# A change to a kernel

A Trainium2 kernel in raw Bass. Each change is traced through the code before it is run; then its result is given, and at the end why.

## The inputs

The reference program's inputs, by name, type and shape:

~~~text
L0_attn_x: float32 [2, 1024, 128]
L0_attn_wq: float32 [128, 128]
L0_attn_bq: float32 [128]
L0_attn_wk: float32 [128, 128]
L0_attn_bk: float32 [128]
L0_attn_wv: float32 [128, 128]
L0_attn_bv: float32 [128]
L0_attn_wo: float32 [128, 128]
L0_attn_bo: float32 [128]
L0_ffn_w1_w: float32 [512, 128]
L0_ffn_w1_s: float32 [512]
L0_ffn_w2_w: float32 [512, 128]
L0_ffn_w2_s: float32 [512]
L0_ffn_h1_w: float32 [512, 512]
L0_ffn_h1_s: float32 [512]
L0_ffn_h2_w: float32 [512, 512]
L0_ffn_h2_s: float32 [512]
L0_ffn_w3_w: float32 [128, 512]
L0_ffn_w3_s: float32 [128]
~~~

## The kernel

This version passes the check below. Parts that the changes do not touch are left out, as marked.

~~~python
from contextlib import ExitStack
import concourse.bass as bass
from concourse import mybir
ALU = mybir.AluOpType
ACT = mybir.ActivationFunctionType
AX = mybir.AxisListType
F32 = mybir.dt.float32
F32R = mybir.dt.float32r
BF16 = mybir.dt.bfloat16
P = 128
B, L, D = 2, 1024, 128
H, DH = 16, 8
HID = 512
TOK = B * L
SCALE = 1.0 / H ** 0.5
EPS = 1e-5
C = 512
NC_ = TOK // C
HG = 4
NG = H // HG
G_ALL = B * NG
QC = L // C
ARENA = 16512
SLOT_BYTES = 16384
LATE_AT = ARENA + 6 * SLOT_BYTES + TOK * 4 + 3 * D * 4
U_ALL = G_ALL * QC
KT = L // P
PARTS = 3
HALVES = 2
ROWS = DH * HALVES * HALVES
GROUP = 64
MROWS = GROUP
TROWS = MROWS - PARTS
PAIR = HG // 2
QT = C // P
TURNS = HG * QT
LEAD = 10
RUN = 3
AHEAD = 2 * (TURNS + LEAD)
WHOLE = TURNS + LEAD - RUN
RUN_BEFORE = 2
PER = 4
STEPS = PER * KT
ITERS = U_ALL // PER
LOAD_INC = [16 * 8, 16 * 4]
STORE_INC = 16 * HALVES
MROW_INC = 32
MT = HID // P
TILES = C // P
FIRST_BANKS, LATE_BANKS = [7, 0, 6, 1], (4, 5)
MAX_BANK = 2
JOB_BANKS = [0, 1, 6, 7]
STEPS_ALL = U_ALL * KT
SCORES = U_ALL * KT * HG
RUN_COLS = C * RUN // HG
RUNS = (2 * U_ALL * TURNS - AHEAD + RUN - 1) // RUN
TAIL = (RUN * (RUNS + RUN_BEFORE)) // HG
GROUPS_ALL = RUNS + STEPS_ALL - (TAIL - 1)
TURN_AT = {min((2 * TURNS * (w + 1) - 1 - AHEAD) // RUN + 2, RUNS): w for w in range(1, U_ALL)}
def heads(n):
    return ((1, 0, 3, 2), (1, 3, 0, 2))[n // HG >= TAIL][n % HG]
def scores_of(g):
    if g < RUNS:
        return range(RUN * (g + RUN_BEFORE), RUN * (g + RUN_BEFORE + 1))
    k = g - RUNS + TAIL - 1
    return range((k + 1) * HG, min((k + 2) * HG, SCORES))
def turn_halves(g):
    return range(AHEAD + RUN * g, min(AHEAD + RUN * (g + 1), 2 * U_ALL * TURNS)) if g < RUNS else range(0)
def pieces_of(g):
    if g < 0:
        return []
    if g >= RUNS:
        k = g - RUNS + TAIL - 1
        return [(k, 0, C)]
    c0, c1 = RUN_COLS * g, RUN_COLS * (g + 1) if g < RUNS - 1 else (TAIL - 1) * C
    return [(k, max(c0 - k * C, 0), min(c1 - k * C, C)) for k in range(c0 // C, (c1 - 1) // C + 1)]
def unit_from(g):
    return next((k // KT for k, c0, _ in pieces_of(g) if c0 == 0 and k % KT == 0), None)
def unit_to(g):
    return next((k // KT for k, _, c1 in pieces_of(g) if c1 == C and k % KT == KT - 1), None)
def bank_plan():
    order, last, plan = FIRST_BANKS[:-1], {}, {}
    held = FIRST_BANKS[-1]
    def place(key):
        bank = order.pop(0)
        order.append(bank)
        plan[key] = bank, last.get(bank)
        last[bank] = key
    place(("max", 0))
    for g in range(-RUN_BEFORE, GROUPS_ALL):
        if g in TURN_AT and g < RUNS:
            place(("max", TURN_AT[g]))
        for n in scores_of(g):
            if n == TAIL * HG:
# ... lines 95 to 97 left out
        if g in TURN_AT and g >= RUNS:
            place(("max", TURN_AT[g]))
        w = unit_from(g)
        if w == 0:
# ... lines 102 to 109 left out
PLAN = bank_plan()
WO_BANK, X1T_BANK, INEXACT_BANK = [2, 3, 6, 7], [2, 3, 6, 7], 2
GATE_BANKS, GELU_BANK = [(0, 2, 6), (0, 2, 4)], 4
W3_BANK, BACK_BANK = [6, 6, 0, 6, 2], [7, 7, 1, 7, 3]
SLICE = {"w1": 0, "w2": 1, "h1": 2, "h2": 2 + MT, "w3": 2 + 2 * MT}
SLICES = 3 + 2 * MT
LATE = SLICES + TOK // P * D // HID
PIECE = LATE // (ITERS - 1)
FLAGGED, FOLDS = 8, 7
W_STEPS = range(0, 2 * SLICES, 2)
W_RUNS = [RUNS - 26 + 5 * n // 2 for n in range(SLICES)]
STAGES = [(name, 2 * b + c) for b in range(B) for name in ("gate", "h1", "h2") for c in range(2)]
SLOT = dict(zip(STAGES, (0, 1, 2, 3, 0, 1, 2, 3, 0, 1, 2, 3)))
GELUS = [s for s in STAGES if s[0] != "gate"]
RING = 4
MOVES = [(0, 0, 8), (1, 0, 6), (1, 6, 7), (1, 7, 8)]
MOVED = [16 * HG * ((u1 - u0 + QC - 1) // QC) for _, u0, u1 in MOVES]
PIECES = [(0, 0, 4), (1, 0, 4), (2, 0, 4), (3, 0, 2), (3, 2, 4)]
JOBS = [("k", 0), ("k", 1), ("q", 0), ("q", 1), ("k", 2), ("k", 3), ("q", 2), ("q", 3)]
EARLY = 4
WARM, FILL = 9, 6
def gate_bank(c, m):
    return GATE_BANKS[c // QC][(c % QC * MT + m) % 3]
def head_of(t):
    return 2 * (t % 2) + t % TURNS // (2 * QT), t % TURNS // 2 % QT
def build(nc, xT, wqT, wkT, wvT, woT, bq, bk, bv, bo, late,
          w1s, w2s, h1s, h2s, w3s, k_dram, q_dram, den_dram, out):
    with ExitStack() as ctx:
        def sb(name, shape, dt=F32):
            return ctx.enter_context(nc.sbuf_tensor(name, shape, dt))
        def sem(name):
            return ctx.enter_context(nc.semaphore(name))
# ... lines 142 to 172 left out
        gate, zT = (v_pad[:, :, :, :, :].rearrange("p s k h e -> p (s k h e)")[:, n * 2 * C:(n + 1) * 2 * C]
                    .rearrange("p (s c) -> p s c", s=2) for n in range(2))
        negmax = sb("negmax", [P, 2, 2, TURNS])
        negmin = sb("negmin", [P, 2, TURNS])
        zeros = sb("zeros", [P, TURNS])
        mrest = sb("mrest", [P, TURNS])
        mpart = sb("mpart", [P, 2, P], BF16)
        mT = sb("mT", [P, 2, P])
        x1 = v_sb[:, :, :, :].rearrange("p g k e -> p (g k e)").rearrange("p (t d) -> p t d", d=D)
        hf = sb("hf", [P, RING, C])
        def probs(k):
            if k >= TAIL:
                return probs_2[:, (k - TAIL) % 2]
            return hf if k % 3 == 2 else probs_2[:, k % 3]
        nonzero = hf[:, :, :].rearrange("p n c -> p (n c)").bitcast(BF16)\
            .rearrange("p (n c) -> p n c", c=HID)
        ones = sb("ones", [P, 1], BF16)
# ... lines 190 to 195 left out
        ps = ctx.enter_context(nc.psum_tensor("ps", [P, 8, C], F32))
        def turned(w):
            return ps[:, PLAN["max", w][0], :].bitcast(BF16)[:, 0:P]
        in_x = [sem(f"in_x{c}") for c in range(NC_)]
        in_k, in_q, in_v = sem("in_k"), sem("in_q"), sem("in_v")
# ... lines 201 to 221 left out
        max_taken = sem("max_taken")
        max_preset = sem("max_preset")
        max_ready = sem("max_ready")
        msplit_step = sem("msplit_step")
# ... lines 226 to 268 left out
        def half(t):
            return t.bitcast(F32R)
        def tile_before(stage, m):
            n = STAGES.index(stage)
            if n == 0:
                return []
            name, c = STAGES[n - 1]
            if name == "gate":
                return [(gate_ready, c * MT + m + 1)]
            return [(gelu_ready, GELUS.index((name, c)) * MT + m + 1)]
        block = ctx.enter_context(nc.Block())
        @block.sync
        def _(sp):
# ... lines 282 to 290 left out
            def store_k(b, j, g0, g1, done):
                rows = slice(g0 * HG * DH, g1 * HG * DH)
                sp.dma_start(k_dram[b * NG + g0:b * NG + g1, :, :, j].rearrange("g h d t -> (g h d) t"),
                             part["k"][j][rows, b * L:(b + 1) * L]).then_inc(done, 16)
            def store_q(c, i, g0, g1, done):
                b, qc = c // QC, c % QC
                rows = slice(g0 * HG * DH, g1 * HG * DH)
                sp.dma_start(q_dram[i, qc, b * NG + g0:b * NG + g1].rearrange("g h d j t -> (g h d) j t"),
                             part["q"][i][rows, c * C:(c + 1) * C].unsqueeze(1)
                             .broadcast_to([(g1 - g0) * HG * DH, HALVES, C])).then_inc(done, 16)
            def load_k(g, slot):
                for r in range(2):
                    for i in range(HALVES):
                        at = r * GROUP + i * HALVES * DH
                        src = k_dram[bass.ds(g, 1), r * PAIR:(r + 1) * PAIR].rearrange("o h d j t -> (o d j) h t")
                        sp.dma_start(kx[at:at + HALVES * DH, slot].bitcast(F32), src).then_inc(rows_in[slot][0], 16)
            def load_q(g, slot, qc):
                for r in range(2):
                    for i in range(HALVES):
                        at = r * GROUP + i * HALVES * DH
                        src = q_dram[i, qc, bass.ds(g, 1), r * PAIR:(r + 1) * PAIR]\
                            .rearrange("o h d j t -> (o d j) h t")
                        sp.dma_start(qx[at:at + HALVES * DH, slot, qc].bitcast(F32), src)\
                          .then_inc(rows_in[slot][qc], 16)
            def load_rows(g, slot):
                load_k(g, slot)
                load_q(g, slot, 0)
                load_q(g, slot, 1)
            def load_max(i, w):
                slot, qc = w // QC % 2, w % QC
                sp.wait_ge(max_copied, i * PER + w + 1)
                for r in range(2):
                    sp.dma_start(qx[r * GROUP + TROWS:r * GROUP + MROWS, slot, qc].bitcast(F32)
                                 .rearrange("i h t -> i (h t)"),
                                 mT[PARTS * TURNS // 2 * r:PARTS * TURNS // 2 * (r + 1), w % 2, :])\
                      .then_inc(mrow_in[w % 2], 16)
# ... lines 327 to 374 left out
            def gather(n):
                b, u0, u1 = MOVES[n]
                sp.wait_ge(unit_out, b * 8 + u1 + 1)
                for j in range(HG):
                    row = attn[32 * j + DH:32 * j + DH + 1, b * 8 + u0:b * 8 + u1, :]
                    sp.dma_start(den_c[n][32 * j:32 * j + 32, :],
                                 row.rearrange("o u c -> o (u c)").rearrange("o (x y) -> o x y", x=32))\
                      .then_inc(den_in[n], 16)
            def spread(n):
                b, u0, u1 = MOVES[n]
                sp.wait_ge(den_ready, n + 1)
                g0, g1 = u0 // QC, (u1 + QC - 1) // QC
                t0, t1 = (0, L) if u1 - u0 >= QC else (u0 % QC * C, u0 % QC * C + C)
                dram = den_dram[b, :, g0:g1, t0:t1]
                sp.dma_start(dram, den_c[n][:, :]).then_inc(den_out, 16)
                sp.wait_ge(den_out, 16 * n + 16)
                for g in range(g0, g1):
                    sp.dma_start(den[g * HG * DH:(g + 1) * HG * DH, b * L + t0:b * L + t1],
                                 dram[:, g - g0].unsqueeze(1).broadcast_to([HG, DH, t1 - t0]))\
                      .then_inc(den_back[n], 16)
            def move(n):
                b, u0, u1 = MOVES[n]
                sp.wait_ge(unit_out, b * 8 + u1 + 1)
                for g in range(u0 // QC, (u1 + QC - 1) // QC):
                    q0, q1 = max(u0, g * QC), min(u1, g * QC + QC)
                    for j in range(HG):
                        sp.dma_start(attn_c[(g * HG + j) * DH:(g * HG + j + 1) * DH,
                                            b * L + (q0 - g * QC) * C:b * L + (q1 - g * QC) * C],
                                     attn[32 * j:32 * j + DH, b * 8 + q0:b * 8 + q1, :]
                                     .rearrange("d u c -> d (u c)")).then_inc(moved[n], 16)
# ... lines 405 to 420 left out
            def store(n, c, t0, t1):
                sp.wait_ge(out_ready, n + 1)
                at = bass.ds(c * TILES + t0, t1 - t0)
                sp.dma_start(out_t[:, at, :], xres[:, at, :]).then_inc(out_in, 16)
# ... lines 425 to 428 left out
        def _(act):
            act.dma_start(wk_sb[:], wkT).then_inc(in_k, 16)
            act.dma_start(wq_sb[:], wqT).then_inc(in_q, 16)
            def warm(func):
                nc.scalar.activation(warmed[:], zeros[:, 0:1], func)
            act.wait_ge(zeros_set, 1)
            nc.scalar.activation(warmed[:], zeros[:, 0:1], ACT.Exp).then_inc(unit_out, 1)
            def bias(name):
                return (bq_sb if name == "q" else bk_sb)[:, 0:1]
            def store_q_first(i):
                act.dma_start(q_dram[i, 0, 0:1].rearrange("g h d j t -> (g h d) j t"),
                              part["q"][i][0:HG * DH, 0:C].unsqueeze(1).broadcast_to([HG * DH, HALVES, C]))\
                   .then_inc(q_first, 16)
# ... lines 442 to 467 left out
            def exp(n):
                act.wait_ge(scores, n + 1)
                nc.scalar.activation(probs(n // HG)[:, heads(n), :], ps[:, PLAN["score", n][0], :], ACT.Exp,
                                     scale=SCALE).then_inc(exp_done, 1)
            attn_flat = arena[1][:, 0:2 * U_ALL * C].bitcast(F32)
            def copy_max(w):
                act.wait_ge(max_turned, w + 1)
                nc.scalar.activation(mT[:, w % 2, :], turned(w), ACT.Copy).then_inc(max_copied, 1)
            def copy_unit(w):
                act.wait_ge(pv_done, (w + 1) * KT)
                nc.scalar.activation(attn_flat[:, w * C:(w + 1) * C], ps[:, PLAN["pv", w][0], :], ACT.Copy)\
                   .then_inc(unit_out, 1)
# ... lines 480 to 503 left out
            def silu(c, m):
                n = c * MT + m
                act.wait_ge(tile_mm, STAGES.index(("gate", c)) * MT + m + 1)
                if n >= 2:
                    act.wait_ge(gated, n - 1)
                nc.scalar.activation(gate[:, m % 2, :], ps[:, gate_bank(c, m), :], ACT.Silu,
                                     scale=s_sb["w1s"][:, m:m + 1]).then_inc(silu_done, 1)
            def round_gate(c, m):
                act.wait_ge(gated, c * MT + m + 1)
                nc.scalar.activation(half(hid[SLOT["gate", c]][:, 0, m, :]), hf[:, m % RING, :],
                                     ACT.Copy).then_inc(gate_high, 1)
            def gelu(name, c, m):
                act.wait_ge(tile_mm, STAGES.index((name, c)) * MT + m + 1)
                for done, count in tile_before((name, c), m):
                    act.wait_ge(done, count)
                bank, scale = ps[:, GELU_BANK + m % 2, :], s_sb[name + "s"][:, m:m + 1]
                nc.scalar.activation(hf[:, m % RING, :], bank, ACT.Gelu, scale=scale).then_inc(gelu_done, 1)
                nc.scalar.activation(half(hid[SLOT[name, c]][:, 0, m, :]), bank, ACT.Gelu, scale=scale)\
                  .then_inc(gelu_done, 1)
            def scale_out(n):
                c, t0, t1 = PIECES[n]
                act.wait_ge(w3_done, n + 1)
                if n >= 2:
                    act.wait_ge(w3_back, n - 1)
                nc.scalar.activation(zT[:, n % 2, 0:(t1 - t0) * P], ps[:, W3_BANK[n], 0:(t1 - t0) * P], ACT.Identity,
                                     scale=s3_sb[:, 0:1]).then_inc(w3_scaled, 1)
            def gate_chunk(c):
                for m in range(MT):
                    silu(c, m)
                    if (c, m) in ((1, MT - 1), (3, MT - 1)):
                        warm(ACT.Gelu)
                    if m % 2 == 1:
                        round_gate(c, m - 1)
            def gelu_chunk(name, c):
                for m in range(MT):
                    gelu(name, c, m)
            act.wait_ge(in_ffn, 80)
            gate_chunk(0)
            gate_chunk(1)
            for name in ("h1", "h2"):
                for c in (0, 1):
                    gelu_chunk(name, c)
            warm(ACT.Silu)
            scale_out(0)
            gate_chunk(2)
            gate_chunk(3)
            scale_out(1)
            for name in ("h1", "h2"):
                for c in (2, 3):
                    for m in range(MT):
                        gelu(name, c, m)
                        if (name, c, m) == ("h2", 3, 1):
                            scale_out(2)
            for n in range(3, len(PIECES)):
                scale_out(n)
        @block.gpsimd
        def _(pool):
            nc.gpsimd.memset(zeros[:], 0.0).then_inc(zeros_set, 1)
            nc.gpsimd.memset(ones[:], 1.0).then_inc(ones_set, 1)
            pool.wait_ge(ones_set, 1)
            for slot in range(2):
                for r in range(2):
                    at = slice(r * GROUP + ROWS, (r + 1) * GROUP)
                    nc.gpsimd.memset(kx[at, slot].bitcast(F32), 1.0).then_inc(ones_set, 1)
                    pool.wait_ge(ones_set, slot * 2 + r + 2)
            nc.gpsimd.memset(power[:], -0.5).then_inc(ones_set, 1)
            nc.gpsimd.memset(v_pad[:], 1.0).then_inc(ones_set, 1)
            nc.gpsimd.memset(mpart[:], 0.0).then_inc(ones_set, 1)
            pool.wait_ge(ones_set, 8)
            nc.gpsimd.memset(ident[:], 1.0).then_inc(ident_ready, 1)
            pool.wait_ge(ident_ready, 1)
            nc.gpsimd.affine_select(out=ident[:], in_=ident[:], compare_op=ALU.is_equal, fill=0.0, base=0,
                                    pattern=[[-1, P]], channel_multiplier=1).then_inc(ident_ready, 1)
            pool.wait_ge(ident_ready, 2)
            nc.gpsimd.tensor_copy(ident_bf[:], ident[:]).then_inc(ident_ready, 1)
            pool.wait_ge(ident_ready, 3)
            def stage_v(g, slot):
                nc.gpsimd.tensor_copy(
                    v_pad[:, slot, :, :, 0:DH],
                    v_sb[:, :, :, :].rearrange("p g k (h d) -> p (g k) h d", h=HG)[:, bass.ds(g * KT, KT), :, :]
                ).then_inc(v_staged, 1)
            def split_max(i, w):
                m, rest = (t.rearrange("p (r n) -> p r n", r=2) for t in (negmin[:, w % 2, :], mrest[:]))
                none = zeros[:, :].rearrange("p (r n) -> p r n", r=2)
                parts = mpart[:, w % 2, 0:PARTS * TURNS].rearrange("p (r i n) -> p i r n", r=2, i=PARTS)
                done = i * (3 * PER) + 3 * w
                pool.wait_ge(max_ready, i * PER + w + 1)
                nc.gpsimd.tensor_tensor(parts[:, 0], m, none, ALU.add).then_inc(msplit_step, 1)
                pool.wait_ge(msplit_step, done + 1)
                nc.gpsimd.tensor_tensor(rest, m, parts[:, 0], ALU.subtract).then_inc(msplit_step, 1)
                pool.wait_ge(msplit_step, done + 2)
                nc.gpsimd.tensor_tensor(parts[:, 1], rest, none, ALU.add).then_inc(msplit_step, 1)
                pool.wait_ge(msplit_step, done + 3)
                nc.gpsimd.tensor_tensor(parts[:, 2], rest, parts[:, 1], ALU.subtract).then_inc(max_split, 1)
            pool.wait_ge(v_ready, 2)
            stage_v(0, 0)
            stage_v(1, 1)
            for n, (name, c) in enumerate(JOBS[EARLY:]):
                at = slice(c * C, (c + 1) * C)
                pool.wait_ge(split_high, EARLY + n + 1)
                nc.gpsimd.tensor_tensor(part[name][1][:, at], proj[:, n, :], part[name][0][:, at],
                                        ALU.subtract).then_inc(split_late, 1)
            split_max(0, 0)
            pool.wait_ge(v_ready, NC_)
            def left_w(n):
                pool.wait_ge(w_rounded, n + 1)
                nc.gpsimd.tensor_tensor(half(w_low[:, n, :]), w_sb[:, n, :], w_high[:, n, :],
                                        ALU.subtract).then_inc(w_left, 1)
            with pool.Fori(0, ITERS - 1) as i:
                split_max(i, 1)
                split_max(i, 2)
                pool.wait_ge(pv_done, i * STEPS + STEPS // 2)
                stage_v(i * 2 + 2, 0)
                split_max(i, 3)
                split_max(i, 4)
                pool.wait_ge(pv_done, i * STEPS + STEPS)
                stage_v(i * 2 + 3, 1)
            def rstds(n, slot, k):
                pool.wait_ge(var_ready, n + 1)
                nc.gpsimd.tensor_scalar(veps[:, slot, 0:k], mv[:, slot, 0:k, 1], EPS, None, ALU.add)\
                  .then_inc(pow_step, 1)
                pool.wait_ge(pow_step, n + 1)
                nc.gpsimd.tensor_tensor(rstd[:, slot, 0:k], veps[:, slot, 0:k], power[:, 0:k], ALU.pow)\
                  .then_inc(rstd_ready, 1)
            def left_gate(c):
                dst = hid[SLOT["gate", c]]
                for m in range(MT):
                    pool.wait_ge((gate_high, gate_high_odd)[m % 2], (c * MT + m) // 2 + 1)
                    if m % 2 == 1:
                        pool.wait_ge(gated, c * MT + m + 1)
                    nc.gpsimd.tensor_tensor(half(dst[:, 1, m, :]), hf[:, m % RING, :], dst[:, 0, m, :],
                                            ALU.subtract).then_inc(gate_ready, 1)
            for k in range(STEPS):
                if k % KT == 3 and k // KT + 1 < PER:
                    split_max(ITERS - 1, k // KT + 1)
                if k in W_STEPS:
                    left_w(W_STEPS.index(k))
                if k == KT:
                    pool.wait_ge(in_mid, 32)
                    nc.gpsimd.tensor_tensor(xres[:], xres[:],
                                            bo_bc[:, :].unsqueeze(1).broadcast_to([P, TOK // P, D]),
                                            ALU.add).then_inc(xres_ready, 1)
            for c in (0, 1):
                rstds(c, c % 2, TILES)
            left_gate(0)
            left_gate(1)
            rstds(2, 0, TILES)
            rstds(3, 1, TILES)
            left_gate(2)
            left_gate(3)
            rstds(NC_, 0, TILES)
            for n in range(1, len(PIECES)):
                c, t0, t1 = PIECES[n]
                rstds(n + NC_, n % 2, t1 - t0)
        @block.vector
        def _(dve):
            def split(n):
                name, c = JOBS[n]
                at = slice(c * C, (c + 1) * C)
                dve.wait_ge(split_high, n + 1)
                nc.vector.scalar_tensor_tensor(
                    out=part[name][1][:, at].bitcast(F32R), in0=ps[:, JOB_BANKS[n % 4], :],
                    scalar=(bq_sb if name == "q" else bk_sb)[:, 0:1], in1=part[name][0][:, at],
                    op0=ALU.add, op1=ALU.subtract).then_inc(split_low, 1)
            def no_rows(slot):
                for r in range(2):
                    at = slice(r * GROUP + ROWS, (r + 1) * GROUP)
                    nc.vector.memset(qx[at, slot].bitcast(F32), 0.0).then_inc(rows_set, 1)
            nc.vector.memset(hf[:, 0, 0:C // 2], 0.0).then_inc(warm_set, 1)
            no_rows(0)
            dve.wait_ge(in_bk, 16)
            dve.wait_ge(in_bq, 16)
            for n in range(EARLY):
                split(n)
            dve.wait_ge(in_v, 32)
            for c in range(NC_):
                dve.wait_ge(v_proj, c + 1)
                b, k0 = c // (NC_ // B), (c % (NC_ // B)) * TILES
                nc.vector.tensor_tensor(
                    v_sb[:, b * NG:(b + 1) * NG, k0:k0 + TILES, :],
                    ps[:, MAX_BANK + c, :].rearrange("p (t g e) -> p g t e", t=TILES, g=NG),
                    bv_bc[:, :].rearrange("p (g e) -> p g e", g=NG).unsqueeze(2)
                    .broadcast_to([P, NG, TILES, HG * DH]),
                    ALU.add).then_inc(v_ready, 1)
            no_rows(1)
            def turn(t):
                dve.wait_ge(max_scores, 2 * t + 2)
                bank = MAX_BANK + 2 * (t % 2)
                h, q = head_of(t)
                nc.vector.tensor_reduce(negmax[:, t // TURNS % 2, 0, h * QT + q:h * QT + q + 1],
                                        ps[:, bank:bank + 2, :], AX.XY, ALU.max, negate=True)\
                  .then_inc(max_taken, 2)
            def turn_half(i, m):
                dve.wait_ge(max_scores, i * (2 * PER * TURNS) + m + 1)
                t = m // 2
                h, q = head_of(t % (PER * TURNS) + PER * TURNS)
                nc.vector.tensor_reduce(negmax[:, t // TURNS % 2, m % 2, h * QT + q:h * QT + q + 1],
                                        ps[:, MAX_BANK + m % 4, :], AX.X, ALU.max, negate=True)\
                  .then_inc(max_taken, 1)
            def larger(i, w):
                dve.wait_ge(max_taken, i * (2 * PER * TURNS) + (w + 1) * 2 * TURNS)
                if w > 0:
                    dve.wait_ge(max_split, i * PER + w)
                nc.vector.tensor_tensor(negmin[:, w % 2, :], negmax[:, w % 2, 0, :], negmax[:, w % 2, 1, :],
                                        ALU.min).then_inc(max_ready, 1)
            nc.vector.memset(negmax[:, :, 1, :], 3.0e38).then_inc(max_preset, 1)
            for t in range(WHOLE):
                turn(t)
                if t == TURNS - 1:
                    dve.wait_ge(max_preset, 1)
                    larger(0, 0)
            def turn_halves_from(i, m0, m1):
                for m in range(m0, m1):
                    turn_half(i, m)
                    if m % (2 * TURNS) == 0:
                        larger(i, m // (2 * TURNS) - 1)
            with dve.Fori(0, ITERS - 1) as i:
                turn_halves_from(i, 2 * WHOLE, 2 * WHOLE + 2 * PER * TURNS)
            def invert(n):
                dve.wait_ge(den_in[n], 64)
                nc.vector.reciprocal(den_c[n][:], den_c[n][:]).then_inc(den_ready, 1)
            def norm(c):
                if c == 0:
                    dve.wait_ge(den_back[0], 16 * NG)
                    dve.wait_ge(moved[0], MOVED[0])
                if c == QC:
                    dve.wait_ge(den_back[1], 16 * (NG - 1))
                    dve.wait_ge(moved[1], MOVED[1])
                if c >= QC:
                    dve.wait_ge(den_back[c], 16)
                    dve.wait_ge(moved[c], MOVED[c])
                at = slice(c * C, (c + 1) * C)
                nc.vector.tensor_tensor(attn_c[:, at], attn_c[:, at], den[:, at], ALU.mult)\
                  .then_inc(chunk_normed, 1)
            def flag(n0, n1, at, done):
                dve.wait_ge(w_left, n1)
                nc.vector.tensor_scalar(nonzero[:, at:at + n1 - n0, :], w_low[:, n0:n1, :], 0.0, None,
                                        ALU.not_equal).then_inc(flagged, 1)
                dve.wait_ge(flagged, done)
            def fold(n, done):
                nc.vector.tensor_tensor(nonzero[:, 0:n, :], nonzero[:, 0:n, :], nonzero[:, n:2 * n, :],
                                        ALU.add).then_inc(flagged, 1)
                dve.wait_ge(flagged, done)
            def statistics(n, slot, psum, add):
                tiles = add.shape[1]
                zc = z[:, slot, 0:tiles]
                nc.vector.tensor_tensor(zc, psum.rearrange("p (t d) -> p t d", t=tiles), add, ALU.add)\
                  .then_inc(z_ready, 1)
                dve.wait_ge(z_ready, n + 1)
                for t in range(tiles):
                    ins = nc.vector.bn_stats(stats[:, t, :], zc[:, t, :])
                ins.then_inc(stats_ready, 1)
                dve.wait_ge(stats_ready, n + 1)
                for t in range(tiles):
                    ins = nc.vector.bn_aggr(mv[:, slot, t, :], stats[:, t, :])
                ins.then_inc(var_ready, 1)
            def normalize(n, slot, dst):
                dve.wait_ge(rstd_ready, n + 1)
                for t in range(dst.shape[1]):
                    ins = nc.vector.tensor_scalar(dst[:, t, :], z[:, slot, t, :], mv[:, slot, t, 0:1],
                                                  rstd[:, slot, t:t + 1], ALU.subtract, ALU.mult)
                return ins
            def first_stats(c):
                dve.wait_ge(wo_done, c + 1)
                if c == 0:
                    dve.wait_ge(xres_ready, 1)
                statistics(c, c % 2, ps[:, WO_BANK[c], :], xres[:, c * TILES:(c + 1) * TILES, :])
            def first_apply(c):
                if c == 0:
                    dve.wait_ge(v_staged, G_ALL)
                normalize(c, c % 2, x1[:, c * TILES:(c + 1) * TILES, :]).then_inc(x1_ready, 1)
            def split_x1(c):
                bank = ps[:, X1T_BANK[c], :]
                dve.wait_ge(x1_turned, c + 1)
                if c >= 2:
                    dve.wait_ge(tile_mm, (STAGES.index(("gate", c - 2)) + 1) * MT)
                nc.vector.tensor_copy(half(x1T[:, c % 2, 0, :]), bank).then_inc(x1_split, 1)
                dve.wait_ge(x1_split, 2 * c + 1)
                nc.vector.tensor_tensor(half(x1T[:, c % 2, 1, :]), bank, x1T[:, c % 2, 0, :], ALU.subtract)\
                  .then_inc(x1_split, 1)
            def gate_tile_out(out, c, m):
                return nc.vector.scalar_tensor_tensor(
                    out=out, in0=ps[:, gate_bank(c, m) + 1, :], scalar=s_sb["w2s"][:, m:m + 1],
                    in1=gate[:, m % 2, :], op0=ALU.mult, op1=ALU.mult)
            def gate_tile(c, m):
                n = c * MT + m
                dve.wait_ge(silu_done, n + 1)
                for done, count in tile_before(("gate", c), m):
                    dve.wait_ge(done, count)
                if m % 2 == 1:
                    gate_tile_out(half(hid[SLOT["gate", c]][:, 0, m, :]), c, m).then_inc(gate_high_odd, 1)
                gate_tile_out(hf[:, m % RING, :], c, m).then_inc(gated, 1)
            def left_gelu(name, c, m):
                n, dst = GELUS.index((name, c)) * MT + m, hid[SLOT[name, c]]
                dve.wait_ge(gelu_done, 2 * n + 2)
                nc.vector.tensor_tensor(half(dst[:, 1, m, :]), hf[:, m % RING, :], dst[:, 0, m, :],
                                        ALU.subtract).then_inc(gelu_ready, 1)
            turn_halves_from(ITERS - 1, 2 * WHOLE, 2 * WHOLE + 4 * KT)
            invert(0)
            turn_halves_from(ITERS - 1, 2 * WHOLE + 4 * KT, 2 * PER * TURNS)
            larger(ITERS - 1, PER - 1)
            dve.wait_ge(max_split, U_ALL)
            norm(0)
            norm(1)
            first_stats(0)
            first_stats(1)
            invert(1)
            first_apply(0)
            first_apply(1)
            flag(0, FLAGGED, 0, 1)
            fold(4, 2)
            split_x1(0)
            split_x1(1)
            fold(2, 3)
            fold(1, 4)
            flag(FLAGGED, SLICES, 1, 5)
            fold(2, 6)
            fold(1, 7)
            dve.wait_ge(counted, 1)
            nc.vector.tensor_reduce(any_more[:], ps[0:1, INEXACT_BANK, :], AX.X, ALU.max)\
              .then_inc(flagged, 1)
            dve.wait_ge(flagged, FOLDS + 1)
            nc.vector.tensor_scalar(inexact[:], any_more[:], 0.0, None, ALU.is_gt).then_inc(inexact_set, 1)
            invert(2)
            dve.wait_ge(in_ffn, 80)
            for m in range(MT):
                gate_tile(0, m)
            invert(3)
            gate_tile(1, 0)
            gate_tile(1, 1)
            gate_tile(1, 2)
            gate_tile(1, 3)
            norm(2)
            for m in range(MT):
                left_gelu("h1", 0, m)
                if m == 2:
                    first_stats(2)
            norm(3)
            first_apply(2)
            for m in range(MT):
                left_gelu("h1", 1, m)
                if m == 2:
                    first_stats(3)
            first_apply(3)
            for m in range(MT):
                left_gelu("h2", 0, m)
                if m == 0:
                    split_x1(2)
            for m in range(MT):
                left_gelu("h2", 1, m)
                if m == 0:
                    split_x1(3)
            def last_stats(n):
                c, t0, t1 = PIECES[n]
                dve.wait_ge(w3_back, n + 1)
                statistics(n + NC_, n % 2, ps[:, BACK_BANK[n], 0:(t1 - t0) * P],
                           x1[:, c * TILES + t0:c * TILES + t1, :])
            def last_apply(n):
                c, t0, t1 = PIECES[n]
                normalize(n + NC_, n % 2, xres[:, c * TILES + t0:c * TILES + t1, :]).then_inc(out_ready, 1)
            for c in (2, 3):
                for m in range(MT):
                    gate_tile(c, m)
            last_stats(0)
            for m in range(MT):
                left_gelu("h1", 2, m)
                if m == 2:
                    last_stats(1)
            last_apply(0)
            for stage in (("h1", 3), ("h2", 2), ("h2", 3)):
                for m in range(MT):
                    if (stage, m) == (("h1", 3), 1):
                        last_apply(1)
                    if (stage, m) == (("h2", 3), 2):
                        last_stats(2)
                    left_gelu(*stage, m)
            last_apply(2)
            last_stats(3)
            dve.wait_ge(out_ready, 3)
            last_stats(4)
            last_apply(3)
            last_apply(4)
        @block.tensor
        def _(pe):
            def busy(n, bank, cols=C):
                for _ in range(n):
                    nc.tensor.matmul(ps[:, bank, 0:cols], nonzero[:, 0, 0:P], nonzero[:, 0, 0:cols],
                                     start=True, stop=True)
            def job(n):
                name, c = JOBS[n]
                pe.wait_ge(in_x[c], 16)
                if n >= EARLY:
                    pe.wait_ge(split_low, n - EARLY + 1)
                nc.tensor.matmul(ps[:, JOB_BANKS[n % 4], :], (wq_sb if name == "q" else wk_sb)[:],
                                 xT_sb[:, c * C:(c + 1) * C], start=True, stop=True).then_inc(job_done, 1)
            pe.wait_ge(warm_set, 1)
            busy(WARM, FIRST_BANKS[0])
            pe.wait_ge(in_k, 16)
            job(0)
            job(1)
            pe.wait_ge(in_q, 16)
            job(2)
            job(3)
            pe.wait_ge(in_v, 32)
            for c in range(NC_):
                pe.wait_ge(in_x[c], 16)
                for t in range(TILES):
# ... lines 911 to 931 left out
            def bank_free(prior):
                if prior is None:
                    return
                kind, n = prior
                if kind == "max":
                    pe.wait_ge(max_copied, n + 1)
                elif kind == "score":
                    pe.wait_ge(exp_done, n + 1)
                elif kind == "unit":
                    pe.wait_ge(unit_out, n + 2)
                else:
                    pe.wait_ge(max_taken, n)
            def turn_max(w):
                pe.wait_ge(max_split, w + 1)
                bank_free(PLAN["max", w][1])
                nc.tensor.transpose(turned(w), mpart[:, w % 2, :], ident_bf[:])\
                  .then_inc(max_turned, 1)
            def score(n):
                w, kt, h = n // (KT * HG), n // HG % KT, heads(n)
                slot, qc = w // QC % 2, w % QC
                bank, prior = PLAN["score", n]
                bank_free(prior)
                if n % (KT * HG) == 0:
                    pe.wait_ge(mrow_in[w % 2], (w // 2 + 1) * MROW_INC)
                at = slice(h // PAIR * GROUP, h // PAIR * GROUP + MROWS)
                nc.tensor.matmul(ps[:, bank, :], kx[at, slot, h % PAIR, kt * P:(kt + 1) * P],
                                 qx[at, slot, qc, h % PAIR, :], start=True, stop=True)\
                  .then_inc(scores, 1)
# ... lines 960 to 1003 left out
            def turn_x1(c):
                pe.wait_ge(x1_ready, c + 1)
                for t in range(TILES):
                    ins = nc.tensor.transpose(ps[:, X1T_BANK[c], t * P:(t + 1) * P],
                                              x1[:, c * TILES + t, :], ident[:])
                ins.then_inc(x1_turned, 1)
            def count():
                pe.wait_ge(flagged, FOLDS)
                pe.wait_ge(x1_split, 1)
                nc.tensor.matmul(ps[0:1, INEXACT_BANK, :], ones[:], nonzero[:, 0, :],
                                 start=True, stop=True).then_inc(counted, 1)
            BEHIND = {STEPS - 11: (out_proj, 0), STEPS - 10: (out_proj, 1),
# ... lines 1016 to 1035 left out
                def product(n, a, j, k, start, stop):
                    stationary, moving = operands(n, a, j, k)
                    return nc.tensor.matmul(dsts[n], half(stationary), half(moving), start=start, stop=stop)
# ... lines 1039 to 1052 left out
            def weight(a, n, cols):
                return (w_high, w_low)[a][:, n, cols]
# ... lines 1055 to 1076 left out
                def operands(_, a, j, k):
                    if m == 0 and a == 0 and j == 0:
                        if name == "h1":
                            pe.wait_ge(gate_ready, c * MT + k + 1)
                        else:
                            pe.wait_ge(gelu_ready, GELUS.index(before) * MT + k + 1)
                    return weight(a, SLICE[name] + k, cols), src[:, j, k, :]
# ... lines 1084 to 1093 left out
                def operands(n, a, j, k):
                    _, t0, t1 = PIECES[pieces[n]]
                    tile = GELUS.index(("h2", c)) * MT + k
                    if n == 0 and a == 0 and j == 0:
                        pe.wait_ge(gelu_done, 2 * tile + 2)
                    if n == 0 and j == 1 and (a == 0 or k == MT - 1):
                        pe.wait_ge(gelu_ready, tile + 1)
                    return weight(a, SLICE["w3"], slice(k * D, (k + 1) * D)), src[:, j, k, t0 * P:t1 * P]
                product_sums([ps[:, W3_BANK[n], 0:(PIECES[n][2] - PIECES[n][1]) * P] for n in pieces], MT, operands,
                             w3_done)
            def w3_turn_back(n):
                c, t0, t1 = PIECES[n]
                pe.wait_ge(w3_scaled, n + 1)
                if n in (1, 3):
                    pe.wait_ge(z_ready, NC_ + (1 if n == 1 else 2))
                for t in range(t1 - t0):
                    at = slice(t * P, (t + 1) * P)
                    ins = nc.tensor.transpose(ps[:, BACK_BANK[n], at], zT[:, n % 2, at], ident[:])
                ins.then_inc(w3_back, 1)
            AFTER = {("h1", 0, 1): (out_proj, 2), ("h1", 1, 1): (out_proj, 3),
# ... lines 1114 to 1130 left out
def kernel(L0_attn_x, L0_attn_wq, L0_attn_bq, L0_attn_wk, L0_attn_bk, L0_attn_wv, L0_attn_bv,
# ... lines 1132 to 1136 left out
    def columns(v, n):
        return np.ascontiguousarray(np.asarray(v).reshape(n, -1).T)
    def turned(w):
        return np.ascontiguousarray(np.asarray(w).T)
    def rows(a):
        return a.reshape(-1, P, a.shape[1]).transpose(1, 0, 2).reshape(P, -1)
# ... lines 1143 to 1157 left out
    args = {n: nc.dram_tensor(f"in_{n}", a.shape, F32, kind="ExternalInput").ap() for n, a in arrays.items()}
    k_dram = nc.dram_tensor("parts_k", (G_ALL, HG, DH, HALVES, L), F32, kind="Internal").ap()
    q_dram = nc.dram_tensor("parts_q", (HALVES, QC, G_ALL, HG, DH, HALVES, C), F32, kind="Internal").ap()
    den_dram = nc.dram_tensor("den", (B, HG, NG, L), F32, kind="Internal").ap()
    out = nc.dram_tensor("out", (TOK, D), F32, kind="ExternalOutput").ap()
# ... lines 1163 to 1166 left out
~~~

## The check

Each version is built for the chip and then run in the instruction-level simulator with its race detector on. The run must end, and the outputs must be finite and agree with the reference within bounds. A version can fail by a data race, a semaphore race, a deadlock, NaN or inf, wrong values, a read of memory that it has not written, or a refusal by the build. The simulator fills memory that was never written with NaN and refuses most reads of bytes that still belong to an earlier tile.

## Change 1, to the kernel above

~~~diff
--- before.py
+++ after.py
@@ -706,6 +706,7 @@
                     dve.wait_ge(max_split, i * PER + w)
                 nc.vector.tensor_tensor(negmin[:, w % 2, :], negmax[:, w % 2, 0, :], negmax[:, w % 2, 1, :],
                                         ALU.min).then_inc(max_ready, 1)
+            nc.vector.tensor_tensor_reduce(hf[:, 1, :], hf[:, 3, :], hf[:, 2, :], 1.0, -3.0e38, ALU.add, ALU.max, mrest[:, 0:1])
             nc.vector.memset(negmax[:, :, 1, :], 3.0e38).then_inc(max_preset, 1)
             for t in range(WHOLE):
                 turn(t)
~~~

### Trace

1. The diff has one hunk. On the vector queue, between the definition of `larger` and the `negmax` memset, it adds one `tensor_tensor_reduce`. The output is `hf[:, 1, :]`, the inputs are `hf[:, 3, :]` and `hf[:, 2, :]`, the scale is 1.0, the seed is -3.0e38, the ops are `ALU.add` and `ALU.max`, and the accumulator target is `mrest[:, 0:1]`. There is no wait and no increment. No PSUM bank, pool tag or loop index is touched.

2. Shapes and memory. `hf = sb("hf", [P, RING, C])` with RING = 4 and C = 512 is fp32, so slots 1, 2 and 3 are each [128, 512] and in range. `mrest` is [P, TURNS] with TURNS = 4 * 4 = 16, so `mrest[:, 0:1]` is [128, 1]. All operands are SBUF and start at partition 0, so the two SBUF inputs share a quadrant and the cross-quadrant hang does not apply. The Trainium skill does not give the argument list of this builder, so its acceptance stays open; the operands themselves break no rule that is stated.

3. Who writes `hf[:, 2, :]` and `hf[:, 3, :]` before this point? The vector queue before it runs `nc.vector.memset(hf[:, 0, 0:C // 2], 0.0)`, `no_rows(0)`, four `split`, four V projections into `v_sb` and `no_rows(1)`. The memset covers slot 0, columns 0 to 255. The others write `part`, `v_sb` and `qx`. None writes slot 2 or 3.

4. Could another engine fill them first? The scalar engine writes `hf` through `probs(k)`: it returns `hf` when `k % 3 == 2` and k < TAIL, so the first such write is the exp of step 2, scores 8 to 11. `exp(n)` waits for `scores`. `score(0)` waits `mrow_in[0]` to reach 32. That increment comes from `load_max`, behind `max_copied`, behind `max_turned`, behind `max_split`. `split_max(0, 0)` waits `max_ready` at 1, which only `larger(0, 0)` gives.

5. `larger(0, 0)` stands in the loop `for t in range(WHOLE)` at t = 15, after the new instruction on the same queue. VectorE's queue is strict FIFO, so the first exp write to `hf` depends on an instruction issued after the new read. No schedule puts that write first.

6. Other writers of `hf`: `gelu`, and `gate_tile_out(hf[:, m % RING, :], ...)`, both in the feed-forward phase, and `flag` and `fold` through the `nonzero` view. All are at the end of the kernel. Pool's printed startup memsets are `zeros`, `ones`, `kx`, `power`, `v_pad`, `mpart` and `ident`; `hf` is not among them. Aliasing does not help on the printed lines: `hf` is its own allocation, and `nonzero` is a view of it. Omitted startup lines cannot be inspected, but no printed consumer needs slots 2 or 3 of `hf` initialised at that time.

7. Does the tensor engine's warm-up collide with the write to slot 1? `busy` reads `nonzero[:, 0, 0:cols]`, at most 512 bf16 = 1024 bytes, which is `hf[:, 0, 0:256]`. Slot 1 begins at byte 2048, so the ranges are disjoint. The later exp overwrite of slot 1 is behind the same chain through `max_ready`.

8. Does the accumulator write to `mrest` meet Pool? `split_max(0, 0)` writes `rest` after `pool.wait_ge(max_ready, 1)`. Between the new instruction and that increment stand the memset and 16 reductions, and `larger(0, 0)` waits `max_taken` at 32, so this pair has the VectorE queue and a semaphore behind it. The full 16 columns are rewritten before `parts[:, 1]` reads them.

9. Neighbours and counts. The new instruction increments nothing, so `max_preset`, `max_taken` and `max_ready` keep their values and no deadlock arises. The memset after it writes `negmax[:, :, 1, :]`, which is disjoint. The result values are dead: slot 1 and `mrest` are overwritten before use, so final values would match the reference if the run reached the end.

10. Weighing. The certain fault is the read of 2 * 512 fp32 words per partition in slots 2 and 3 that nothing printed has written, early in the kernel and on every schedule. Those bytes hold the simulator's NaN fill; the cause is the unwritten read. A refusal by the builder over the instruction form is possible but has no printed support. The forecast is a stop at the new instruction for reading never-written memory.

Verdict before the run: it reads memory that it has not written, or goes out of bounds (chance of passing: 6 in 100).

### Result

The version read memory that it had not written, or went out of bounds.

~~~text
RuntimeError: Attempt to read data for sbuf tensor hf (id: 45) accessed memory that's uninitialized
~~~

## Trying a fix

Steps 3 to 6 found it: the uninitialized read of `hf` is the added `tensor_tensor_reduce` taking `hf[:, 2, :]` and `hf[:, 3, :]`, which nothing has written. Id 45 is only the tensor's number. A repair can fill both slots and await that write.

~~~diff
--- before.py
+++ after.py
@@ -707,4 +707,6 @@
                 nc.vector.tensor_tensor(negmin[:, w % 2, :], negmax[:, w % 2, 0, :], negmax[:, w % 2, 1, :],
                                         ALU.min).then_inc(max_ready, 1)
+            nc.vector.memset(hf[:, 2:4, :], 0.0).then_inc(max_preset, 1)
+            dve.wait_ge(max_preset, 1)
             nc.vector.tensor_tensor_reduce(hf[:, 1, :], hf[:, 3, :], hf[:, 2, :], 1.0, -3.0e38, ALU.add, ALU.max, mrest[:, 0:1])
             nc.vector.memset(negmax[:, :, 1, :], 3.0e38).then_inc(max_preset, 1)
@@ -712,5 +714,5 @@
                 turn(t)
                 if t == TURNS - 1:
-                    dve.wait_ge(max_preset, 1)
+                    dve.wait_ge(max_preset, 2)
                     larger(0, 0)
             def turn_halves_from(i, m0, m1):
~~~

The memset writes both input slots and its awaited increment orders it before the read. The `negmax` memset now raises `max_preset` to 2, which the raised wait counts. Later exp writes to `hf` and Pool's write to `mrest` stay behind `max_ready`. What remains is whether the race detector accepts the unsignalled reduce by queue order, and whether a left-out line counts `max_preset`; both look like small risks. Chance of passing: 86 in 100.

The patched version passed the check.

The run confirms that the filled slots remove the uninitialized read, and that the reduce is accepted without an increment of its own; the patched version was not run on a chip. The patch cures the fault and keeps the whole instruction. It gives up only a reduce free of waits, as the vector queue now awaits one more memset. The raised count on `max_preset` was not tested alone. As no printed line uses the results of the reduce, the fill changes no output; it only makes the values that are read defined.

## Why change 1 failed

By the check, as a rule, every byte that an instruction reads must have been written earlier. Before the change the printed lines kept to this: the exps of k = 2 fill `hf` before its later readers, and `busy` reads only bytes that the vector memset of slot 0 had filled, behind `warm_set`.

On a chip (not run) the failing version would read leftover bytes. By the code its results are dead, because slot 1 and `mrest` are rewritten before any printed consumer reads them. Only the checker objects, as far as the printed lines show.

The trace in hindsight. Steps 3 to 5 decided it, and they hold. Recounted: TAIL is 117, so k = 2 does select `hf`, with scores 8 to 11; WHOLE is 23, so t = 15 lies in the loop; 16 reductions at 2 each give 32 on `max_taken`.

Step 2 left open whether the builder accepts the argument list. The failing run reached a memory read, and the patched version keeps the same instruction and passes, so that doubt is settled. Step 6 rested on left-out startup lines; the message confirms that they do not fill all the `hf` bytes read.

To carry over. When an added instruction borrows an existing buffer as a dummy operand, find the first write to each slice it reads and show that this write comes earlier. Here the earliest possible writer depended on a later instruction of the same queue.
